# Layer 1 destination logits on the windowed path: three-part bf16 table, bf16 one-hot windows and a new place for the logits matmuls in the PE loop

A Trainium2 kernel in raw Bass, reviewed for correctness before it was run.

## The reference

~~~python
import numpy as np
import jax
import jax.numpy as jnp
def _softmax(x, axis=-1):
    return jax.nn.softmax(x, axis=axis)
def _gelu(x):
    return jax.nn.gelu(x, approximate=True)
def _silu(x):
    return jax.nn.silu(x)
def _sigmoid(x):
    return jax.nn.sigmoid(x)
def _layernorm(x, axis=-1, eps=1e-05):
    m = jnp.mean(x, axis=axis, keepdims=True)
    v = jnp.var(x, axis=axis, keepdims=True)
    return (x - m) / jnp.sqrt(v + eps)
def _scatter_add(tgt, idx, src, axis=0):
    return tgt.at[idx].add(src)
def _segment_sum(src, seg, n):
    return jax.ops.segment_sum(src, seg, n)
kernel_name = 'mk_gnn_preln_d2_gnn_r32_623a99'
def setup_inputs(seed: int=0):
    np.random.seed(seed)
    _w = jnp.asarray
    def _rec_inputs():
        import jax
        import jax.numpy as jnp
        _gk = jax.random.key(seed)
        x = -0.000202 + 1 * jax.random.normal(jax.random.fold_in(_gk, 1), (3125, 64), jnp.float32)
        _s = jax.random.randint(jax.random.fold_in(_gk, 2), (50000,), 0, 3125, jnp.int32)
        _d = jax.random.randint(jax.random.fold_in(_gk, 3), (50000,), 0, 3125, jnp.int32)
        _loop = jnp.arange(3125, dtype=jnp.int32)
        src = jnp.concatenate([_s, _d, _loop])
        dst = jnp.concatenate([_d, _s, _loop])
        _o = jnp.argsort(dst, stable=True)
        src = src[_o]
        dst = dst[_o]
        edge_attr_64 = -8.16379e-05 + 0.999858 * jax.random.normal(jax.random.fold_in(_gk, 12), (103125, 64), jnp.float32)
        edge_weight = jax.random.uniform(jax.random.fold_in(_gk, 13), (103125,), jnp.float32, 0.0, 0.0625)
        return (x, src, dst, edge_attr_64, edge_weight)
    x, src, dst, edge_attr_64, edge_weight = _rec_inputs()
    def _L0_gnn_setup():
        import jax, jax.numpy as jnp
        import numpy as np
        N = 3125
        E = 50000
        DN = 64
        DE = 64
        def _w(k, shape):
            fan_in = shape[0]
            return jax.random.normal(k, shape, dtype=jnp.float32) / np.sqrt(fan_in)
        key = jax.random.key(seed)
        ks = jax.random.split(key, 12)
        x = jax.random.normal(ks[0], (N, DN), dtype=jnp.float32)
        e = jax.random.normal(ks[1], (E, DE), dtype=jnp.float32)
        senders = jax.random.randint(ks[2], (E,), 0, N)
        receivers = jax.random.randint(ks[3], (E,), 0, N)
        return {'x': x, 'e': e, 'senders': senders, 'receivers': receivers, 'We1': _w(ks[4], (DE + 2 * DN, DE)), 'be1': jnp.zeros((DE,), jnp.float32), 'We2': _w(ks[5], (DE, DE)), 'be2': jnp.zeros((DE,), jnp.float32), 'We3': _w(ks[6], (DE, DE)), 'be3': jnp.zeros((DE,), jnp.float32), 'Wn1': _w(ks[7], (DN + DE, DN)), 'bn1': jnp.zeros((DN,), jnp.float32), 'Wn2': _w(ks[8], (DN, DN)), 'bn2': jnp.zeros((DN,), jnp.float32), 'Wn3': _w(ks[9], (DN, DN)), 'bn3': jnp.zeros((DN,), jnp.float32)}
    _L0_gnn_all = _L0_gnn_setup()
    _L0_gnn_in = {k: v for k, v in _L0_gnn_all.items() if k in ('We1', 'be1', 'We2', 'be2', 'We3', 'be3', 'Wn1', 'bn1', 'Wn2', 'bn2', 'Wn3', 'bn3')}
    del _L0_gnn_all
    def _L1_gnn_setup():
        import jax, jax.numpy as jnp
        import numpy as np
        V = 3125
        C = 64
        D = 64
        W = 8
        DEG = 16
        E = V * DEG
        key = jax.random.key(seed)
        k = jax.random.split(key, 6)
        data = jax.random.normal(k[0], (V, C), dtype=jnp.float32)
        edge_src = jnp.repeat(jnp.arange(V, dtype=jnp.int32), DEG)
        edge_dst = jax.random.randint(k[1], (E,), 0, V, dtype=jnp.int32)
        edge_vals = jnp.full((E,), 1.0 / DEG, dtype=jnp.float32)
        var_u = 0.1 * jax.random.normal(k[2], (C, W), dtype=jnp.float32)
        var_c = 0.1 * jax.random.normal(k[3], (W,), dtype=jnp.float32)
        var_w = 0.1 * jax.random.normal(k[4], (W, C, D), dtype=jnp.float32)
        var_b = 0.1 * jax.random.normal(k[5], (D,), dtype=jnp.float32)
        return {'data': data, 'edge_src': edge_src, 'edge_dst': edge_dst, 'edge_vals': edge_vals, 'var_u': var_u, 'var_c': var_c, 'var_w': var_w, 'var_b': var_b}
    _L1_gnn_all = _L1_gnn_setup()
    _L1_gnn_in = {k: v for k, v in _L1_gnn_all.items() if k in ('var_u', 'var_c', 'var_w', 'var_b')}
    del _L1_gnn_all
    return {'x': x, 'src': src, 'dst': dst, 'edge_attr_64': edge_attr_64, 'edge_weight': edge_weight, 'L0_gnn_We1': _L0_gnn_in['We1'], 'L0_gnn_be1': _L0_gnn_in['be1'], 'L0_gnn_We2': _L0_gnn_in['We2'], 'L0_gnn_be2': _L0_gnn_in['be2'], 'L0_gnn_We3': _L0_gnn_in['We3'], 'L0_gnn_be3': _L0_gnn_in['be3'], 'L0_gnn_Wn1': _L0_gnn_in['Wn1'], 'L0_gnn_bn1': _L0_gnn_in['bn1'], 'L0_gnn_Wn2': _L0_gnn_in['Wn2'], 'L0_gnn_bn2': _L0_gnn_in['bn2'], 'L0_gnn_Wn3': _L0_gnn_in['Wn3'], 'L0_gnn_bn3': _L0_gnn_in['bn3'], 'L1_gnn_var_u': _L1_gnn_in['var_u'], 'L1_gnn_var_c': _L1_gnn_in['var_c'], 'L1_gnn_var_w': _L1_gnn_in['var_w'], 'L1_gnn_var_b': _L1_gnn_in['var_b']}
def reference(x, src, dst, edge_attr_64, edge_weight, L0_gnn_We1, L0_gnn_be1, L0_gnn_We2, L0_gnn_be2, L0_gnn_We3, L0_gnn_be3, L0_gnn_Wn1, L0_gnn_bn1, L0_gnn_Wn2, L0_gnn_bn2, L0_gnn_Wn3, L0_gnn_bn3, L1_gnn_var_u, L1_gnn_var_c, L1_gnn_var_w, L1_gnn_var_b):
    import jax
    import jax.numpy as jnp
    def _L0_gnn_ref(x, e, senders, receivers, We1, be1, We2, be2, We3, be3, Wn1, bn1, Wn2, bn2, Wn3, bn3):
        import jax, jax.numpy as jnp
        import numpy as np
        N = 3125
        E = 50000
        DN = 64
        DE = 64
        def _w(k, shape):
            fan_in = shape[0]
            return jax.random.normal(k, shape, dtype=jnp.float32) / np.sqrt(fan_in)
        h = jnp.concatenate([e, x[senders], x[receivers]], axis=-1)
        h = jax.nn.relu(h @ We1 + be1)
        h = jax.nn.relu(h @ We2 + be2)
        e_new = h @ We3 + be3
        agg = jax.ops.segment_sum(e_new, receivers, num_segments=N)
        g = jnp.concatenate([x, agg], axis=-1)
        g = jax.nn.relu(g @ Wn1 + bn1)
        g = jax.nn.relu(g @ Wn2 + bn2)
        x_new = g @ Wn3 + bn3
        return x_new
    def _L1_gnn_ref(data, edge_src, edge_dst, edge_vals, var_u, var_c, var_w, var_b):
        import jax, jax.numpy as jnp
        import numpy as np
        V = 3125
        C = 64
        D = 64
        W = 8
        DEG = 16
        E = V * DEG
        num_v = data.shape[0]
        x_u = data @ var_u
        x_v = data @ -var_u
        logits = x_u[edge_src] + x_v[edge_dst] + var_c
        q = jax.nn.softmax(logits, axis=-1)
        x_sep = data[edge_dst] * edge_vals[:, None]
        y = jnp.zeros((num_v, var_w.shape[-1]), dtype=data.dtype)
        for m in range(var_c.shape[0]):
            agg = jax.ops.segment_sum(q[:, m:m + 1] * x_sep, edge_src, num_segments=num_v)
            y = y + agg @ var_w[m]
        return y + var_b
    h = jnp.maximum(_layernorm(x, axis=-1), 0.0)
    x = x + _L0_gnn_ref(h, edge_attr_64, src, dst, L0_gnn_We1, L0_gnn_be1, L0_gnn_We2, L0_gnn_be2, L0_gnn_We3, L0_gnn_be3, L0_gnn_Wn1, L0_gnn_bn1, L0_gnn_Wn2, L0_gnn_bn2, L0_gnn_Wn3, L0_gnn_bn3)
    h = jnp.maximum(_layernorm(x, axis=-1), 0.0)
    x = x + _L1_gnn_ref(h, src, dst, edge_weight, L1_gnn_var_u, L1_gnn_var_c, L1_gnn_var_w, L1_gnn_var_b)
    return x
_drawn_inputs = setup_inputs
def setup_inputs(seed=0):
    import zlib
    import numpy as np
    out = dict(_drawn_inputs(seed))
    spreads = {'L0_gnn_be1': (0.0, 0.1),
     'L0_gnn_be2': (0.0, 0.1),
     'L0_gnn_be3': (0.0, 0.1),
     'L0_gnn_bn1': (0.0, 0.683),
     'L0_gnn_bn2': (0.0, 0.678),
     'L0_gnn_bn3': (0.0, 0.378)}
    factors = {'edge_weight': 8.0, 'L1_gnn_var_u': 8.0, 'L1_gnn_var_c': 8.0, 'L1_gnn_var_b': 2.732}
    for name, (base, spread) in spreads.items():
        noise = np.random.default_rng([zlib.crc32(name.encode()), seed]).standard_normal(out[name].shape)
        drawn = base * np.exp(spread * noise) if base else spread * noise
        out[name] = jnp.asarray(drawn.astype(out[name].dtype))
    for name, factor in factors.items():
        out[name] = (out[name] * factor).astype(out[name].dtype)
    return out
~~~

## The kernel before

This version passed the check below.

Parts that the change does not touch are left out, as marked.

~~~python
from contextlib import ExitStack
import concourse.bass as bass
from concourse import mybir
F32 = mybir.dt.float32
I32 = mybir.dt.int32
BF16 = mybir.dt.bfloat16
ALU = mybir.AluOpType
ACT = mybir.ActivationFunctionType
AX_X = mybir.AxisListType.X
N = 3125
E = 103125
D = 64
M = 8
P = 125
NB = N // P
NT = E // P
TG = 3
NG = NT // TG
GE = TG * P
PAIRS = NG // 2
TRASH = N
ROWS = N + P
IC = 75
NIC = NT // IC
DC = D + 1
ZC = M * D
RB = 4
TURNS = NG // RB
WG = 64
WT = 16
CB = 4
NCH = -(-NB // CB)
CW = CB * P
EPS = 1e-5
ROUND = 1.5 * 2.0 ** 23
PARTS = 3
TW = 256
def chunk_blocks(c):
    return range(c * CB, min(NB, c * CB + CB))
def chunk_cols(c):
    return c * CW, min(N, c * CW + CW)
def build_gnn(nc, a, out):
    tA = nc.dram_tensor("table_src", (N, D), F32, kind="Internal").ap()
    tB = nc.dram_tensor("table_dst", (N, D), F32, kind="Internal").ap()
    tU = nc.dram_tensor("table_logit_src", (N, M), F32, kind="Internal").ap()
    tV = nc.dram_tensor("table_logit_dst", (N, M), F32, kind="Internal").ap()
    tZ = nc.dram_tensor("table_value_dst", (N * M, D), F32, kind="Internal").ap()
    tLo = nc.dram_tensor("sources_mod_p", (E,), BF16, kind="Internal").ap()
    tZrow = tZ.rearrange("(n m) f -> n (m f)", m=M)
    sum0 = [nc.dram_tensor(f"sum0_{q}", (ROWS, DC), F32, kind="Internal").ap() for q in range(TG)]
    sum1 = [nc.dram_tensor(f"sum1_{q}", (ROWS, D), F32, kind="Internal").ap() for q in range(TG)]
    with ExitStack() as ctx:
        def sb(name, shape, dt=F32):
            return ctx.enter_context(nc.sbuf_tensor(name, shape, dt))
        def sem(name):
            return ctx.enter_context(nc.semaphore(name))
        pair = [ctx.enter_context(nc.psum_tensor(f"banks{k}", [128, 1024], F32)) for k in range(4)]
        bank = [pair[k // 2][:, k % 2 * 512:(k % 2 + 1) * 512] for k in range(8)]
        ident = sb("ident", [128, 128])
        tri = sb("tri", [P, P])
        trash = sb("trash", [P, 1])
        w_ab = sb("w_ab", [DC, 2 * D])
        w_ex = sb("w_ex", [128, D])
# ... lines 64 to 73 left out
        ones = sb("ones", [1, P])
        iota_g = sb("iota_g", [P, WG])
        part = sb("part", [P, 1])
        src_i = sb("src_i", [P, NT + RB * TG], I32)
# ... lines 78 to 82 left out
        base = sb("base", [P, NT])
        base_p = sb("base_p", [P, NG])
        rel_g = sb("rel_g", [P, NT])
        rel_t = sb("rel_t", [P, NT])
# ... lines 87 to 107 left out
        zrow = sb("zrow", [P, 2, ZC])
        vrow = sb("vrow", [P, NB, M])
        urow = sb("urow", [P, NB, M])
        X = sb("X", [128, RB, TG, 2 * D])
        Y = sb("Y", [P, 2, TG, D])
        XT = sb("XT", [128, RB, GE])
        H1 = sb("H1", [DC, RB, GE])
        H2 = sb("H2", [P, RB, TG, DC])
        KB = sb("KB", [P, RB, GE], I32)
        S = sb("S", [P, RB, TG, P])
        SL = sb("SL", [P, 2, TG, P])
        dd = sb("dd", [P, 4, TG])
        C = sb("C", [P, 2, TG, DC])
        C1 = sb("C1", [P, RB, TG, D])
        slot_s = sb("slot_s", [P, RB, TG], I32)
        slot_d = sb("slot_d", [P, 2, TG], I32)
        slot_c = sb("slot_c", [P, RB, TG], I32)
        U = sb("U", [P, RB, TG, M])
        V = sb("V", [P, 2, TG, M])
        Z = sb("Z", [P, 2, TG, ZC])
        zero = Z[:].rearrange("p j q f -> p (j q f)")[:, 0:(NB + 1) * DC].rearrange("p (b f) -> p b f", f=DC)
        KBT = sb("KBT", [WG, RB, GE], I32)
        OT = sb("OT", [WG, RB, GE])
        BW = sb("BW", [WG, RB, D])
        VW = sb("VW", [WG, RB, M])
        L = sb("L", [P, RB, TG, M])
        EX = sb("EX", [P, RB, TG, M])
        r4 = sb("r4", [P, 4, TG])
        r8 = sb("r8", [P, TG, NB])
        abf = ab[:].rearrange("p b f -> p (b f)")
        LOB = abf[:, 0:RB * GE // 2].bitcast(BF16).rearrange("p (j e) -> p j e", j=RB)
        TM = abf[:, RB * GE // 2:RB * GE // 2 + TG * NB * M].rearrange("p (q h m) -> p q h m", q=TG, m=M)
        u_at = RB * GE // 2 + TG * NB * M
        u_parts = abf[:, u_at:u_at + PARTS * NB * M // 2].bitcast(BF16).rearrange("p (k n) -> p k n", k=PARTS)
        u_rest = abf[:, u_at + PARTS * NB * M // 2:u_at + PARTS * NB * M // 2 + NB * M]
        hi_raw = ab[0:IC].rearrange("p b f -> p (b f)")[:, 0:NT // IC * P]
        smf = sm[0:IC].rearrange("p q b f -> p (q b f)")
        lo_at = 3 * NT // IC * P
        lo_bf = smf[:, lo_at:lo_at + (NT // IC * P + 1) // 2].bitcast(BF16)[:, 0:NT // IC * P].rearrange(
            "p (c e) -> p c e", e=P)
        OLT = H2[:].rearrange("p j q f -> p (j q f)")[:, 0:RB * GE // 2].bitcast(BF16).rearrange(
            "p (j e) -> p j e", j=RB)
        HM = r8[:]
        flat = Z[:].rearrange("p j q f -> p (j q f)")
        at_oe, at_oh, at_end = RB * TG * WT * M, RB * TG * (WT * M + WG), RB * TG * (WT * M + WG + WT)
        Q = flat[:, 0:at_oe].rearrange("p (j q n m) -> p j q n m", j=RB, q=TG, m=M)
        OE = flat[:, at_oe:at_oh].rearrange("p (j q n) -> p j q n", j=RB, q=TG)
        OH = flat[:, at_oh:at_end].rearrange("p (j q n) -> p j q n", j=RB, q=TG)
        ZW = X[:, :, :, 0:D]
        R = XT
        weights_in = sem("weights_in")
# ... lines 159 to 177 left out
        sp_go = sem("sp_go")
        sum_dve, sum_pe, sum_act = sem("sum_dve"), sem("sum_pe"), sem("sum_act")
        sums1_in = sem("sums1_in")
        sT_ready = sem("sT_ready")
        flag_ready = sem("flag_ready")
        win_dve = sem("win_dve")
        win_pe = sem("win_pe")
        x_load = [sem(f"x_load{j}") for j in range(RB)]
        kbt_load = [[sem(f"kbt_load{l}_{j}") for j in range(RB)] for l in range(2)]
        kb_load = [[sem(f"kb_load{l}_{j}") for j in range(RB)] for l in range(2)]
        bw_load = [sem(f"bw_load{j}") for j in range(RB)]
        zw_load = [sem(f"zw_load{j}") for j in range(RB)]
        f_T, f_XT, f_OT, f_h1, f_H1, f_h2, f_H2, f_OE, f_seg, f_acc, f_dd, f_chain, f_SL, f_cnt = (
            sem(f"f_{n}") for n in ("T", "XT", "OT", "h1", "H1", "h2", "H2", "OE", "seg", "acc", "dd", "chain", "SL", "cnt"))
        lo_out = sem("lo_out")
        lo_load = [sem(f"lo_load{j}") for j in range(RB)]
        u_HM, u_log, u_max, u_sum, u_rec, u_scale, u_head, u_OH = (
            sem(f"u_{n}") for n in ("HM", "log", "max", "sum", "rec", "scale", "head", "OH"))
        u_OLT, u_cand, u_TM, u_sel = sem("u_OLT"), sem("u_cand"), sem("u_TM"), sem("u_sel")
        u_OT, u_V, u_S, u_L, u_EX, u_Q, u_R, u_RS, u_C, u_CS = (
            sem(f"u_{n}") for n in ("OT", "V", "S", "L", "EX", "Q", "R", "RS", "C", "CS"))
        slots_ready = [sem(f"slots_ready{l}") for l in range(2)]
        dve_g = [sem(f"dve_group{l}") for l in range(2)]
        act_g = [sem(f"act_group{l}") for l in range(2)]
        pe_g = [sem(f"pe_group{l}") for l in range(2)]
        D0_S, D0_SL, D0_CNT, D0_ONE, D0_OFF, D0_MUL, D0_IDX, D0_SUM, D0_C, DVE0 = *range(1, 10), 9
        A0_XT, A0_H1, A0_H2, ACT0 = 1, 2, 3, 3
        P0_T, P0_H1, P0_H2, P0_C, PE0 = 1, 2, 3, 4, 4
        (D1_S, D1_SL, D1_CNT, D1_ONE, D1_OFF, D1_MUL, D1_IDX, D1_LOG, D1_MAX, D1_SUB, D1_SUM, D1_REC, D1_QS,
         D1_QW, D1_Z, D1_C, DVE1) = *range(1, 17), 16
        A1_EXP, ACT1 = 1, 1
        P1_C, PE1 = 1, 1
        class Steps:
            def __init__(self):
                self.n, self.at = 0, {}
            def add(self, *names):
                for name in names:
                    self.n += 1
                    self.at[name] = self.n
        dv, ac, pe_ = Steps(), Steps(), Steps()
        dv.add("rawf", "hi1", "hi2", "hi3", "lo", "ones0", "ones2", "onesH1", "onesH2", "neg_u", "pads", "padd", "w_ex")
        for k in range(6):
            dv.add(("turned", k), ("turned_f", k))
        dv.add("sh1", "sh2", "sh3")
        dv.add("mean", "xc", "sq", "var", "rstd", "norm", "relu")
        for c in range(NCH):
            dv.add(("ab", c))
        for c in range(NCH):
            dv.add(("agg", c))
        for c in range(NCH):
            dv.add(("x1", c))
        dv.add("mean'", "xc'", "sq'", "var'", "rstd'", "norm'", "relu'")
        for b in range(NB):
            dv.add(("z", b), ("u", b))
        dv.add("u1", "r1", "u2", "r2", "u3", "y01", "y012", "yx", "y")
        ac.add("std")
        for c in range(NCH):
            ac.add(("hT", c))
        for c in range(NCH):
            ac.add(("g1", c))
        for c in range(NCH):
            ac.add(("g2", c))
        ac.add("std'")
        for c in range(NCH):
            ac.add(("h'T", c))
        for k in range(6):
            pe_.add(("turn", k))
        for c in range(NCH):
            pe_.add(("hT", c))
        for c in range(NCH):
# ... lines 248 to 255 left out
        def done_dve(eng, name):
            eng.wait_ge(dve_step, dv.at[name])
        def done_act(eng, name):
            eng.wait_ge(act_step, ac.at[name])
        def done_pe(eng, name):
            eng.wait_ge(pe_step, pe_.at[name])
        DEPTH = 6
# ... lines 263 to 282 left out
        edge_in = a["edge_attr_64"]
        nodes = "(b p) f -> p b f"
        WIN_SPAN = 20
        WL = 19
        block = ctx.enter_context(nc.Block())
        @block.sync
        def _(sp):
            sp.dma_start(rawi[:, 0], a["src"].rearrange("(c q p) -> q c p", q=IC, p=P)).then_inc(idx_in, 16)
            sp.dma_start(rawi[:, 1], a["dst"].rearrange("(c q p) -> q c p", q=IC, p=P)).then_inc(idx_in, 16)
            sp.dma_start(raw[:, 2], a["edge_weight"].rearrange("(c q p) -> q c p", q=IC, p=P)).then_inc(idx_in, 16)
            sp.dma_start(x[:], a["x"].rearrange(nodes, p=P)).then_inc(x_in, 16)
            We1 = a["L0_gnn_We1"]
            loads = [
# ... lines 296 to 312 left out
            for q in range(TG):
                sp.dma_start(sum0[q].rearrange(nodes, p=P), zero).then_inc(zero_out, 16)
                sp.dma_start(sum1[q].rearrange(nodes, p=P), zero[:, :, 0:D]).then_inc(zero_out, 16)
            done_dve(sp, "lo")
            sp.dma_start(tLo.rearrange("(c q p) -> q c p", q=IC, p=P), lo_bf).then_inc(lo_out, 16)
            done_dve(sp, ("ab", NCH - 1))
            sp.dma_start(tA.rearrange(nodes, p=P), ab[:, :, 0:D]).then_inc(table_out, 16)
            sp.dma_start(tB.rearrange(nodes, p=P), ab[:, :, D:2 * D]).then_inc(table_out, 16)
            flag_ = load_flag(sp)
            with sp.If(flag_):
                def rows0w(t, j):
                    g = RB * t + j
                    done(sp, f_T, t, j, RB)
                    sp.dma_start(X[0:P, j, :, 0:D], edge_in[bass.ds(g * GE, GE), :].rearrange("(q p) f -> p q f", p=P)
                                 ).then_inc(x_load[j], 16)
                    done(sp, f_OT, t, j, RB)
                    sp.sem_inc(sp_go, 1)
                    sp.dma_start(KBT[:, j, :], a["dst"][bass.ds(g * GE, GE)].partition_broadcast(WG)
                                 ).then_inc(kbt_load[0][j], 16)
                    done(sp, f_h1, t, j, RB)
                    sp.sem_inc(sp_go, 1)
                    first = sp.value_load(base_gi[0:1, bass.ds(g, 1)], min_val=0, max_val=N - WG)
                    sp.dma_start(BW[:, j, :], tB[bass.ds(first, WG), :]).then_inc(bw_load[j], 16)
                sp.wait_ge(table_out, 32)
                over_groups(sp, lambda t, j: back(rows0w, t, j, 0))
            with sp.Else():
                def rows0(i, j):
                    g = 2 * i + j
                    sp.wait_ge(pe_g[0], g * PE0 + P0_T)
                    sp.wait_ge(dve_g[0], g * DVE0 + D0_S)
                    sp.dma_start(X[0:P, j, :, 0:D], edge_in[bass.ds(g * GE, GE), :].rearrange("(q p) f -> p q f", p=P)
                                 ).then_inc(rows_in[0][j], 16)
                    sp.dma_start(KB[:, j, :], a["dst"][bass.ds(g * GE, GE)].partition_broadcast(P)
                                 ).then_inc(rows_in[0][j], 16)
                with sp.Fori(0, PAIRS) as i:
                    rows0(i, 0)
                    rows0(i, 1)
                rows0(PAIRS, 0)
                for q in range(TG):
                    sp.wait_ge(scat[0][q], 16 * NG)
                for q in range(TG):
                    sp.dma_start(sm[:, q], sum0[q][0:N, :].rearrange(nodes, p=P)).then_inc(sums_in, 16)
            for b in range(NB):
                done_dve(sp, ("u", b))
                sp.dma_start(tZrow[b * P:(b + 1) * P, :], zrow[:, b % 2, :]).then_inc(z_out[b % 2], 16)
            sp.dma_start(tU.rearrange(nodes, p=P), urow[:]).then_inc(table_out, 16)
            sp.dma_start(tV.rearrange(nodes, p=P), vrow[:]).then_inc(table_out, 16)
            flag_ = load_flag(sp)
            with sp.If(flag_):
                def rows1w(t, j):
                    g = RB * t + j
                    done(sp, u_V, t, j, RB)
                    sp.sem_inc(sp_go, 1)
                    first = sp.value_load(base_gi[0:1, bass.ds(g, 1)], min_val=0, max_val=N - WG)
                    sp.dma_start(VW[:, j, :], tV[bass.ds(first, WG), :]).then_inc(bw_load[j], 16)
                def rows1z(t, j):
                    g = RB * t + j
                    done(sp, u_C, t, j, RB)
                    sp.sem_inc(sp_go, 1)
                    for q in range(TG):
                        first = sp.value_load(base_ti[0:1, bass.ds(g * TG + q, 1)], min_val=0, max_val=N - WT)
                        sp.dma_start(ZW[:, j, q, :], tZ[bass.ds(first * M, WT * M), :]).then_inc(zw_load[j], 16)
                sp.wait_ge(table_out, 64)
                sp.wait_ge(z_out[0], 16 * (NB - NB // 2))
                sp.wait_ge(z_out[1], 16 * (NB // 2))
                def body1w(t, j):
                    back(rows1w, t, j, 0)
                    back(rows1z, t, j, 3)
                over_groups(sp, body1w)
            with sp.Else():
                def rows1(i, j):
                    g = 2 * i + j
                    sp.wait_ge(dve_g[1], g * DVE1 + D1_S)
                    sp.dma_start(KB[:, j, :], a["src"][bass.ds(g * GE, GE)].partition_broadcast(P)
                                 ).then_inc(rows_in[1][j], 16)
                with sp.Fori(0, PAIRS) as i:
                    rows1(i, 0)
                    rows1(i, 1)
                rows1(PAIRS, 0)
            for q in range(TG):
                sp.wait_ge(scat[1][q], 16 * NG)
            for q in range(TG):
                sp.dma_start(sm[:, q, :, 0:D], sum1[q][0:N, :].rearrange(nodes, p=P)).then_inc(sums1_in, 16)
            done_dve(sp, "y")
            sp.dma_start(out.rearrange(nodes, p=P), h[:]).then_inc(y_out, 16)
            sp.wait_ge(y_out, 16)
        @block.gpsimd
        def _(pool):
# ... lines 401 to 412 left out
            pool.iota(trash[:], [[0, 1]], base=TRASH, channel_multiplier=1,
                      allow_small_or_imprecise_dtypes=True).then_inc(const_ready, 1)
            pool.iota(part[:], [[0, 1]], base=0, channel_multiplier=1,
                      allow_small_or_imprecise_dtypes=True).then_inc(const_ready, 1)
            pool.iota(iota_g[:], [[1, WG]], base=0, channel_multiplier=0,
                      allow_small_or_imprecise_dtypes=True).then_inc(const_ready, 1)
            def gathers0w(t, j):
                done(pool, slots_ready[0], t, j)
                pool.sem_inc(pool_go, 1)
                for q in range(TG):
                    pool.indirect_dma_start(X[0:P, j, q, D:2 * D], None, tA,
                                            bass.IndirectOffsetOnAxis(ap=slot_s[:, j, q:q + 1], axis=0)
                                            ).then_inc(gat_a[0][j][q], 16)
            def scatters1w(t, j):
                done(pool, u_CS, t, j)
                for q in range(TG):
                    pool.wait_ge(scat[1][q], 16 * (RB * t + j))
                    pool.sem_inc(retired[1], 1)
                    pool.indirect_dma_start(sum1[q], bass.IndirectOffsetOnAxis(ap=slot_c[:, j, q:q + 1], axis=0),
                                            C1[:, j, q, :], None, compute_op=ALU.add).then_inc(scat[1][q], 16)
            def body1w(t, j):
                back(scatters1w, t, j, 5)
            def gathers(l, i, j):
# ... lines 436 to 438 left out
                for q in range(TG):
                    to_a = X[0:P, j, q, D:2 * D] if l == 0 else U[:, j, q, :]
                    to_b = Y[:, j, q, :] if l == 0 else Z[:, j, q, :]
                    pool.indirect_dma_start(to_a, None, tA if l == 0 else tU,
                                            bass.IndirectOffsetOnAxis(ap=slot_s[:, j, q:q + 1], axis=0)
                                            ).then_inc(gat_a[l][j][q], 16)
                    pool.indirect_dma_start(to_b, None, tB if l == 0 else tZrow,
                                            bass.IndirectOffsetOnAxis(ap=slot_d[:, j, q:q + 1], axis=0)
                                            ).then_inc(gat_b[l][j][q], 16)
                    if l == 1:
                        pool.indirect_dma_start(V[:, j, q, :], None, tV,
                                                bass.IndirectOffsetOnAxis(ap=slot_d[:, j, q:q + 1], axis=0)
                                                ).then_inc(gat_v[j][q], 16)
            def scatters(l, i, j):
# ... lines 453 to 486 left out
        def _(act):
# ... lines 488 to 490 left out
            def slots(l, i, j):
                g = 2 * i + j
                act.copy(slot_s[:, j, :], src_i[:, bass.ds(g * TG, TG)])
                act.copy(slot_d[:, j, :], dst_i[:, bass.ds(g * TG, TG)]).then_inc(slots_ready[l], 1)
            norm_std("std", "var")
            for c in range(NCH):
# ... lines 497 to 499 left out
            def group0(i, j):
                g = 2 * i + j
                act.wait_ge(pe_g[0], (g + 2) * PE0 + P0_T)
                act.copy(XT[:, j, :], bank[j % 2][:, 0:GE]).then_inc(act_g[0], 1)
                slots(0, i + 1, j)
                act.wait_ge(pe_g[0], (g + 2) * PE0 + P0_H1)
                act.activation(H1[0:D, j, :], bank[2 + j % 2][0:D, 0:GE], ACT.Relu).then_inc(act_g[0], 1)
                act.wait_ge(pe_g[0], (g + 2) * PE0 + P0_H2)
                act.activation(H2[:, j, :, 0:D], bank[4 + j % 2][0:P, 0:TG * D].rearrange("p (q f) -> p q f", q=TG),
# ... lines 509 to 513 left out
            def slots_w(l, t, j):
                act.copy(slot_s[:, j, :], src_i[:, bass.ds((RB * t + j) * TG, TG)]).then_inc(slots_ready[l], 1)
            def turned_w(t, j):
                done(act, f_T, t, j)
                done(act, f_h1, t, j, RB)
                act.copy(XT[:, j, :], bank[j % 2][:, 0:GE]).then_inc(f_XT, 1)
                slots_w(0, t + 1, j)
            def hidden1_w(t, j):
                done(act, f_h1, t, j)
                done(act, f_h2, t, j, RB)
                act.activation(H1[0:D, j, :], bank[2 + j % 2][0:D, 0:GE], ACT.Relu).then_inc(f_H1, 1)
            def hidden2_w(t, j):
                done(act, f_h2, t, j)
# ... lines 527 to 578 left out
            def reduced_w(t, j):
                done(act, u_R, t, j)
                done(act, u_C, t, j, RB)
                act.copy(R[:, j, :], bank[2 + j % 2][:, 0:GE]).then_inc(u_RS, 1)
            def combined_w(t, j):
                g = RB * t + j
# ... lines 585 to 588 left out
            def rows1_w(t, j):
                at = bass.ds((RB * t + j) * GE, GE)
                done(act, u_OT, t, j, RB)
                act.dma_start(KBT[:, j, :], a["dst"][at].partition_broadcast(WG)).then_inc(kbt_load[1][j], 16)
                done(act, u_S, t, j, RB)
                act.dma_start(KB[:, j, :], a["src"][at].partition_broadcast(P)).then_inc(kb_load[1][j], 16)
# ... lines 595 to 617 left out
        def _(dve):
# ... lines 619 to 716 left out
            def equal_rows(l, i, j, keys):
# ... lines 718 to 729 left out
                dve.wait_ge(s, base + D0_CNT)
                dve.tensor_scalar(dd[:, 1], dd[:, 0], 1.0, None, ALU.min).then_inc(s, 1)
                dve.tensor_scalar(dd[:, 2], kf, -1.0, trash[:, 0:1], ALU.mult, ALU.add).then_inc(s, 1)
                dve.wait_ge(s, base + D0_OFF)
# ... lines 734 to 758 left out
            def add_window(t, j):
# ... lines 760 to 762 left out
                to = sT[:, bass.ds(first, WG)]
                dve.tensor_tensor(to, to, bank[6 + j % 2][0:DC, 0:WG], ALU.add).then_inc(f_acc, 1)
            def same_before(t, j):
                g = RB * t + j
# ... lines 767 to 773 left out
            def count_before(t, j):
                g = RB * t + j
                done(dve, f_SL, t, j)
                dve.tensor_reduce(counts[:, bass.ds(g * TG, TG)], SL[:, j % 2], AX_X, ALU.add).then_inc(f_cnt, 1)
            def body0w(t, j):
                back(window_t, t, j, 0)
# ... lines 780 to 784 left out
            with dve.If(flag_):
# ... lines 786 to 788 left out
                dve.wait_ge(f_cnt, NG)
                dve.tensor_scalar(counts[:], counts[:], 1.0, None, ALU.min).then_inc(f_chain, 1)
                dve.tensor_scalar(base[:], src_f[:], -1.0, trash[:, 0:1], ALU.mult, ALU.add).then_inc(f_chain, 1)
                dve.wait_ge(f_chain, 2)
# ... lines 793 to 815 left out
            for b in range(NB):
# ... lines 817 to 820 left out
                dve.tensor_copy(urow[:, b, :], bank[2 * (b % 2) + 1][0:P, M:2 * M])
                step(dve.tensor_copy(vrow[:, b, :], bank[2 * (b % 2) + 1][0:P, 0:M]))
            def group1(i, j):
                g = 2 * i + j
# ... lines 825 to 834 left out
                dve.tensor_tensor(L[:, j], L[:, j], r4[:, 0].unsqueeze(2).to_broadcast([P, TG, M]),
                                  ALU.subtract).then_inc(s, 1)
                dve.wait_ge(act_g[1], (g + 2) * ACT1 + A1_EXP)
                dve.tensor_reduce(r4[:, 1], EX[:, j], AX_X, ALU.add).then_inc(s, 1)
                dve.wait_ge(s, base + D1_SUM)
                dve.reciprocal(r4[:, 2], r4[:, 1]).then_inc(s, 1)
                dve.wait_ge(s, base + D1_REC)
                dve.tensor_tensor(r4[:, 3], r4[:, 2], wgt[:, bass.ds(g * TG, TG)], ALU.mult).then_inc(s, 1)
                dve.wait_ge(s, base + D1_QS)
                dve.tensor_tensor(EX[:, j], EX[:, j], r4[:, 3].unsqueeze(2).to_broadcast([P, TG, M]),
                                  ALU.mult).then_inc(s, 1)
                dve.wait_ge(s, base + D1_QW)
                for q in range(TG):
                    zq = Z[:, j, q, 0:M * D].rearrange("p (m f) -> p m f", m=M)
                    last = dve.tensor_tensor(zq, zq, EX[:, j, q].unsqueeze(2).to_broadcast([P, M, D]), ALU.mult)
                last.then_inc(s, 1)
                dve.wait_ge(pe_g[1], (g + 2) * PE1 + P1_C)
                dve.tensor_copy(C1[:, j], bank[6 + j % 2][0:P, 0:TG * D].rearrange("p (q f) -> p q f", q=TG)
                                ).then_inc(s, 1)
            done_dve(dve, ("u", NB - 1))
            of_u = urow[:].rearrange("p b m -> p (b m)")
            step(dve.tensor_copy(u_parts[:, 0, :], of_u))
            done_dve(dve, "u1")
            step(dve.tensor_tensor(u_rest, of_u, u_parts[:, 0, :], ALU.subtract))
            done_dve(dve, "r1")
            step(dve.tensor_copy(u_parts[:, 1, :], u_rest))
            done_dve(dve, "u2")
            step(dve.tensor_tensor(u_rest, u_rest, u_parts[:, 1, :], ALU.subtract))
            done_dve(dve, "r2")
            step(dve.tensor_copy(u_parts[:, 2, :], u_rest))
            def window1_t(t, j):
                dve.wait_ge(kbt_load[1][j], (t + 1) * 16)
                done(dve, u_V, t, j, RB)
                dve.tensor_scalar(OT[:, j, :], KBT[:, j, :], base_p[0:WG, bass.ds(RB * t + j, 1)], None,
                                  ALU.is_equal).then_inc(u_OT, 1)
            def sources_t(t, j):
                dve.wait_ge(lo_load[j], (t + 1) * 16)
                done(dve, u_cand, t, j, RB)
                dve.tensor_scalar(OLT[:, j, :], LOB[:, j, :], part[:, 0:1], None, ALU.is_equal).then_inc(u_OLT, 1)
            def block_mask(t, j):
                done(dve, u_TM, t, j, 1)
                dve.tensor_tensor(HM, iota_g[:, 0:NB].unsqueeze(1).to_broadcast([P, TG, NB]),
                                  src_hi[:, bass.ds((RB * t + j) * TG, TG)].unsqueeze(2).to_broadcast([P, TG, NB]),
                                  ALU.is_equal).then_inc(u_HM, 1)
            def choose(t, j):
                done(dve, u_HM, t, j)
                done(dve, u_cand, t, j)
                done(dve, u_sel, t, j, 1)
                cand = pair[3 * (j % 2)][0:P, 0:TG * TW].rearrange("p (q n) -> p q n", q=TG)[:, :, 0:NB * M]
# ... lines 884 to 888 left out
            def same_source(t, j):
                kf = src_f[:, bass.ds((RB * t + j) * TG, TG)]
                dve.wait_ge(kb_load[1][j], (t + 1) * 16)
                done(dve, u_R, t, j, RB)
# ... lines 893 to 903 left out
            def logits_less_max(t, j):
                done(dve, u_max, t, j)
                dve.tensor_tensor(L[:, j], L[:, j], r4[:, 0].unsqueeze(2).to_broadcast([P, TG, M]),
                                  ALU.subtract).then_inc(u_L, 1)
            def exp_sums(t, j):
                done(dve, u_EX, t, j)
# ... lines 910 to 913 left out
            def edge_scales(t, j):
                done(dve, u_rec, t, j)
                dve.tensor_tensor(r4[:, 3], r4[:, 2], wgt[:, bass.ds((RB * t + j) * TG, TG)],
                                  ALU.mult).then_inc(u_scale, 1)
            def head_weights(t, j):
# ... lines 919 to 921 left out
            def tile_window(t, j):
                done(dve, u_Q, t, j, RB)
                dve.tensor_tensor(OH[:, j], iota_g[:, 0:WT].unsqueeze(1).to_broadcast([P, TG, WT]),
                                  rel_t[:, bass.ds((RB * t + j) * TG, TG)].unsqueeze(2).to_broadcast([P, TG, WT]),
                                  ALU.is_equal).then_inc(u_OH, 1)
            def window_weights(t, j):
# ... lines 928 to 965 left out
        def _(pe):
# ... lines 967 to 1001 left out
            def group0(i, j):
# ... lines 1003 to 1008 left out
                pe.wait_ge(act_g[0], (g + 2) * ACT0 + A0_XT)
                pe.matmul(bank[2 + j % 2][0:D, 0:GE], w_ex[:], XT[:, j, :], start=True, stop=True).then_inc(pe_g[0], 1)
                pe.wait_ge(act_g[0], (g + 2) * ACT0 + A0_H1)
                for q in range(TG):
# ... lines 1013 to 1028 left out
            def layer1_w(t, j):
                done(pe, f_OT, t, j)
                pe.wait_ge(bw_load[j], (t + 1) * 16)
                done(pe, f_XT, t, j)
                done(pe, f_H1, t, j, 2)
# ... lines 1034 to 1043 left out
            def segment_w(t, j):
# ... lines 1045 to 1047 left out
                for q in range(TG):
                    last = pe.matmul(bank[6 + j % 2][0:DC, 0:WG], H2[:, j, q, :], OE[:, j, q, :],
                                     start=(q == 0), stop=(q == TG - 1))
                last.then_inc(f_seg, 1)
# ... lines 1052 to 1072 left out
            for c in range(NCH):
                lo, hi = chunk_cols(c)
                if c >= 2:
                    done_dve(pe, ("agg", c - 2))
                pe.matmul(bank[2 + c % 2][0:D, 0:hi - lo], w3[:], sT[:, lo:hi], start=True, stop=True
                          ).then_inc(pe_step, 1)
            done_dve(pe, ("agg", NCH - 1))
            for c in range(NCH):
                lo, hi = chunk_cols(c)
                if c >= 2:
                    done_act(pe, ("g1", c - 2))
                pe.matmul(bank[c % 2][0:D, 0:hi - lo], wn1h[:], hT[:, lo:hi], start=True, stop=False)
                pe.matmul(bank[c % 2][0:D, 0:hi - lo], wn1a[:], nT2[0:D, lo:hi], start=False, stop=True
                          ).then_inc(pe_step, 1)
            done_act(pe, ("g1", NCH - 1))
            for c in range(NCH):
                lo, hi = chunk_cols(c)
                if c >= 2:
                    done_act(pe, ("g2", c - 2))
                pe.matmul(bank[c % 2][0:D, 0:hi - lo], wn2[:], hT[:, lo:hi], start=True, stop=True
                          ).then_inc(pe_step, 1)
            done_act(pe, ("g2", NCH - 1))
            for c in range(NCH):
                if c >= 2:
                    done_dve(pe, ("x1", c - 2))
                for n, b in enumerate(chunk_blocks(c)):
                    last = pe.matmul(bank[4 + c % 2][0:P, n * D:(n + 1) * D], nT2[:, b * P:(b + 1) * P], wn3[:],
                                     start=True, stop=True)
                last.then_inc(pe_step, 1)
            done_dve(pe, "relu'")
            turn_nodes("h'T", lambda b: h[:, b, :], D, "h'T")
            done_act(pe, ("h'T", NCH - 1))
            for b in range(NB):
                if b >= 2:
                    done_dve(pe, ("u", b - 2))
                pe.matmul(bank[2 * (b % 2)][0:P, :], hT[0:D, b * P:(b + 1) * P],
                          w_z[:].rearrange("c m d -> c (m d)"), start=True, stop=True)
                pe.matmul(bank[2 * (b % 2) + 1][0:P, 0:2 * M], hT[:, b * P:(b + 1) * P], w_u[:],
                          start=True, stop=True).then_inc(pe_step, 1)
            done_dve(pe, ("u", NB - 1))
            def group1(i, j):
                g = 2 * i + j
                pe.wait_ge(dve_g[1], (g + 2) * DVE1 + D1_Z)
                for q in range(TG):
                    for m in range(M):
                        last = pe.matmul(bank[6 + j % 2][0:P, q * D:(q + 1) * D], S[:, j, q, :],
                                         Z[:, j, q, m * D:(m + 1) * D], start=(m == 0), stop=(m == M - 1))
                last.then_inc(pe_g[1], 1)
            def logits_w(t, j):
                done(pe, u_OT, t, j)
                pe.wait_ge(bw_load[j], (NG - j + RB - 1) // RB * 16 + (t + 1) * 16)
                done(pe, u_log, t, j, 1)
                for q in range(TG):
                    last = pe.matmul(bank[4][0:P, q * M:(q + 1) * M],
                                     OT[:, j, q * P:(q + 1) * P], VW[:, j, :], start=True, stop=True)
                last.then_inc(u_V, 1)
            def candidates_w(t, j):
                done(pe, u_OLT, t, j)
                done(pe, u_TM, t, j, 2)
                for q in range(TG):
                    for k in range(PARTS):
                        last = pe.matmul(pair[3 * (j % 2)][0:P, q * TW:q * TW + NB * M],
                                         OLT[:, j, q * P:(q + 1) * P], u_parts[:, k, :],
                                         start=(k == 0), stop=(k == PARTS - 1))
                last.then_inc(u_cand, 1)
            def reduce_w(t, j):
                done(pe, u_Q, t, j)
                done(pe, u_S, t, j)
                done(pe, u_RS, t, j, 2)
                for q in range(TG):
                    last = pe.matmul(bank[2 + j % 2][:, q * P:(q + 1) * P], Q[:, j, q].rearrange("p n m -> p (n m)"),
                                     S[:, j, q, :], start=True, stop=True)
                last.then_inc(u_R, 1)
            def combine_w(t, j):
                done(pe, u_RS, t, j)
                pe.wait_ge(zw_load[j], (t + 1) * 16 * TG)
                done(pe, u_CS, t, j, 1)
                for q in range(TG):
                    last = pe.matmul(bank[5][0:P, q * D:(q + 1) * D], R[:, j, q * P:(q + 1) * P],
                                     ZW[:, j, q, :], start=True, stop=True)
                last.then_inc(u_C, 1)
            def body1w(t, j):
                back(candidates_w, t, j, 0)
                back(reduce_w, t, j, 4)
                back(combine_w, t, j, 5)
                back(logits_w, t, j, 0)
            flag_ = load_flag(pe)
            with pe.If(flag_):
                done_dve(pe, "u3")
                over_groups(pe, body1w)
            with pe.Else():
                with pe.Fori(0, PAIRS) as i:
                    group1(i, 0)
                    group1(i, 1)
                group1(PAIRS, 0)
NAMES = ["x", "src", "dst", "edge_attr_64", "edge_weight", "L0_gnn_We1", "L0_gnn_be1", "L0_gnn_We2", "L0_gnn_be2",
         "L0_gnn_We3", "L0_gnn_be3", "L0_gnn_Wn1", "L0_gnn_bn1", "L0_gnn_Wn2", "L0_gnn_bn2", "L0_gnn_Wn3",
         "L0_gnn_bn3", "L1_gnn_var_u", "L1_gnn_var_c", "L1_gnn_var_w", "L1_gnn_var_b"]
def kernel(**inputs):
    import numpy as _np
    import concourse.bacc as _bacc
# ... lines 1174 to 1177 left out
    for name in NAMES:
        v = _np.ascontiguousarray(inputs[name])
        arrays[f"in_{name}"] = v
        aps[name] = nc.dram_tensor(f"in_{name}", v.shape, _mybir.dt.from_np(v.dtype), kind="ExternalInput").ap()
    out = nc.dram_tensor("out_0", (N, D), _mybir.dt.float32, kind="ExternalOutput").ap()
# ... lines 1183 to 1186 left out
~~~

## The change

The windowed layer 1 path computes each edge's destination logit as a one-hot matmul over a 64-row window, in fp32. The change splits the destination logits into three bf16 parts whose sum restores the fp32 value and stores them in a DRAM table `tV3`. It loads windows of that table, builds the one-hot in bf16 and accumulates three bf16 matmuls per tile in PSUM. The logits matmuls move to the head of the PE body with a lag of one group, so the tensor engine runs cheaper bf16 work at the same accuracy.

~~~diff
--- before.py
+++ after.py
@@ -44,8 +44,9 @@
     tB = nc.dram_tensor("table_dst", (N, D), F32, kind="Internal").ap()
     tU = nc.dram_tensor("table_logit_src", (N, M), F32, kind="Internal").ap()
     tV = nc.dram_tensor("table_logit_dst", (N, M), F32, kind="Internal").ap()
     tZ = nc.dram_tensor("table_value_dst", (N * M, D), F32, kind="Internal").ap()
+    tV3 = nc.dram_tensor("table_logit_dst_parts", (N, PARTS * M), BF16, kind="Internal").ap()
     tLo = nc.dram_tensor("sources_mod_p", (E,), BF16, kind="Internal").ap()
     tZrow = tZ.rearrange("(n m) f -> n (m f)", m=M)
     sum0 = [nc.dram_tensor(f"sum0_{q}", (ROWS, DC), F32, kind="Internal").ap() for q in range(TG)]
     sum1 = [nc.dram_tensor(f"sum1_{q}", (ROWS, D), F32, kind="Internal").ap() for q in range(TG)]
@@ -128,9 +129,9 @@
         zero = Z[:].rearrange("p j q f -> p (j q f)")[:, 0:(NB + 1) * DC].rearrange("p (b f) -> p b f", f=DC)
         KBT = sb("KBT", [WG, RB, GE], I32)
         OT = sb("OT", [WG, RB, GE])
         BW = sb("BW", [WG, RB, D])
-        VW = sb("VW", [WG, RB, M])
+        VW = sb("VW", [WG, RB, PARTS, M], BF16)
         L = sb("L", [P, RB, TG, M])
         EX = sb("EX", [P, RB, TG, M])
         r4 = sb("r4", [P, 4, TG])
         r8 = sb("r8", [P, TG, NB])
@@ -139,8 +140,11 @@
         TM = abf[:, RB * GE // 2:RB * GE // 2 + TG * NB * M].rearrange("p (q h m) -> p q h m", q=TG, m=M)
         u_at = RB * GE // 2 + TG * NB * M
         u_parts = abf[:, u_at:u_at + PARTS * NB * M // 2].bitcast(BF16).rearrange("p (k n) -> p k n", k=PARTS)
         u_rest = abf[:, u_at + PARTS * NB * M // 2:u_at + PARTS * NB * M // 2 + NB * M]
+        v_at = u_at + PARTS * NB * M // 2 + NB * M
+        v_parts = abf[:, v_at:v_at + PARTS * NB * M // 2].bitcast(BF16).rearrange("p (b k m) -> p b k m", k=PARTS, m=M)
+        OT1 = OT[:].rearrange("n j e -> n (j e)")[:, 0:RB * GE // 2].bitcast(BF16).rearrange("n (j e) -> n j e", j=RB)
         hi_raw = ab[0:IC].rearrange("p b f -> p (b f)")[:, 0:NT // IC * P]
         smf = sm[0:IC].rearrange("p q b f -> p (q b f)")
         lo_at = 3 * NT // IC * P
         lo_bf = smf[:, lo_at:lo_at + (NT // IC * P + 1) // 2].bitcast(BF16)[:, 0:NT // IC * P].rearrange(
@@ -189,8 +193,9 @@
         zw_load = [sem(f"zw_load{j}") for j in range(RB)]
         f_T, f_XT, f_OT, f_h1, f_H1, f_h2, f_H2, f_OE, f_seg, f_acc, f_dd, f_chain, f_SL, f_cnt = (
             sem(f"f_{n}") for n in ("T", "XT", "OT", "h1", "H1", "h2", "H2", "OE", "seg", "acc", "dd", "chain", "SL", "cnt"))
         lo_out = sem("lo_out")
+        v3_out = sem("v3_out")
         lo_load = [sem(f"lo_load{j}") for j in range(RB)]
         u_HM, u_log, u_max, u_sum, u_rec, u_scale, u_head, u_OH = (
             sem(f"u_{n}") for n in ("HM", "log", "max", "sum", "rec", "scale", "head", "OH"))
         u_OLT, u_cand, u_TM, u_sel = sem("u_OLT"), sem("u_cand"), sem("u_TM"), sem("u_sel")
@@ -228,9 +233,9 @@
             dv.add(("x1", c))
         dv.add("mean'", "xc'", "sq'", "var'", "rstd'", "norm'", "relu'")
         for b in range(NB):
             dv.add(("z", b), ("u", b))
-        dv.add("u1", "r1", "u2", "r2", "u3", "y01", "y012", "yx", "y")
+        dv.add("v1", "vr1", "v2", "vr2", "v3", "u1", "r1", "u2", "r2", "u3", "y01", "y012", "yx", "y")
         ac.add("std")
         for c in range(NCH):
             ac.add(("hT", c))
         for c in range(NCH):
@@ -356,24 +361,27 @@
                 done_dve(sp, ("u", b))
                 sp.dma_start(tZrow[b * P:(b + 1) * P, :], zrow[:, b % 2, :]).then_inc(z_out[b % 2], 16)
             sp.dma_start(tU.rearrange(nodes, p=P), urow[:]).then_inc(table_out, 16)
             sp.dma_start(tV.rearrange(nodes, p=P), vrow[:]).then_inc(table_out, 16)
+            done_dve(sp, "v3")
+            sp.dma_start(tV3.rearrange(nodes, p=P), v_parts.rearrange("p b k m -> p b (k m)")).then_inc(v3_out, 16)
             flag_ = load_flag(sp)
             with sp.If(flag_):
                 def rows1w(t, j):
                     g = RB * t + j
                     done(sp, u_V, t, j, RB)
                     sp.sem_inc(sp_go, 1)
                     first = sp.value_load(base_gi[0:1, bass.ds(g, 1)], min_val=0, max_val=N - WG)
-                    sp.dma_start(VW[:, j, :], tV[bass.ds(first, WG), :]).then_inc(bw_load[j], 16)
+                    sp.dma_start(VW[:, j].rearrange("n k m -> n (k m)"), tV3[bass.ds(first, WG), :]).then_inc(bw_load[j], 16)
                 def rows1z(t, j):
                     g = RB * t + j
                     done(sp, u_C, t, j, RB)
                     sp.sem_inc(sp_go, 1)
                     for q in range(TG):
                         first = sp.value_load(base_ti[0:1, bass.ds(g * TG + q, 1)], min_val=0, max_val=N - WT)
                         sp.dma_start(ZW[:, j, q, :], tZ[bass.ds(first * M, WT * M), :]).then_inc(zw_load[j], 16)
                 sp.wait_ge(table_out, 64)
+                sp.wait_ge(v3_out, 16)
                 sp.wait_ge(z_out[0], 16 * (NB - NB // 2))
                 sp.wait_ge(z_out[1], 16 * (NB // 2))
                 def body1w(t, j):
                     back(rows1w, t, j, 0)
@@ -850,8 +858,19 @@
                 last.then_inc(s, 1)
                 dve.wait_ge(pe_g[1], (g + 2) * PE1 + P1_C)
                 dve.tensor_copy(C1[:, j], bank[6 + j % 2][0:P, 0:TG * D].rearrange("p (q f) -> p q f", q=TG)
                                 ).then_inc(s, 1)
+            rest = u_rest.rearrange("p (b m) -> p b m", m=M)
+            step(dve.tensor_copy(v_parts[:, :, 0, :], vrow[:]))
+            done_dve(dve, "v1")
+            step(dve.tensor_tensor(rest, vrow[:], v_parts[:, :, 0, :], ALU.subtract))
+            done_dve(dve, "vr1")
+            step(dve.tensor_copy(v_parts[:, :, 1, :], rest))
+            done_dve(dve, "v2")
+            step(dve.tensor_tensor(rest, rest, v_parts[:, :, 1, :], ALU.subtract))
+            done_dve(dve, "vr2")
+            step(dve.tensor_copy(v_parts[:, :, 2, :], rest))
+            done_dve(dve, "v3")
             done_dve(dve, ("u", NB - 1))
             of_u = urow[:].rearrange("p b m -> p (b m)")
             step(dve.tensor_copy(u_parts[:, 0, :], of_u))
             done_dve(dve, "u1")
@@ -864,9 +883,9 @@
             step(dve.tensor_copy(u_parts[:, 2, :], u_rest))
             def window1_t(t, j):
                 dve.wait_ge(kbt_load[1][j], (t + 1) * 16)
                 done(dve, u_V, t, j, RB)
-                dve.tensor_scalar(OT[:, j, :], KBT[:, j, :], base_p[0:WG, bass.ds(RB * t + j, 1)], None,
+                dve.tensor_scalar(OT1[:, j, :], KBT[:, j, :], base_p[0:WG, bass.ds(RB * t + j, 1)], None,
                                   ALU.is_equal).then_inc(u_OT, 1)
             def sources_t(t, j):
                 dve.wait_ge(lo_load[j], (t + 1) * 16)
                 done(dve, u_cand, t, j, RB)
@@ -1122,10 +1141,11 @@
                 done(pe, u_OT, t, j)
                 pe.wait_ge(bw_load[j], (NG - j + RB - 1) // RB * 16 + (t + 1) * 16)
                 done(pe, u_log, t, j, 1)
                 for q in range(TG):
-                    last = pe.matmul(bank[4][0:P, q * M:(q + 1) * M],
-                                     OT[:, j, q * P:(q + 1) * P], VW[:, j, :], start=True, stop=True)
+                    for k in range(PARTS):
+                        last = pe.matmul(bank[4][0:P, q * M:(q + 1) * M], OT1[:, j, q * P:(q + 1) * P],
+                                         VW[:, j, k, :], start=(k == 0), stop=(k == PARTS - 1))
                 last.then_inc(u_V, 1)
             def candidates_w(t, j):
                 done(pe, u_OLT, t, j)
                 done(pe, u_TM, t, j, 2)
@@ -1151,12 +1171,12 @@
                     last = pe.matmul(bank[5][0:P, q * D:(q + 1) * D], R[:, j, q * P:(q + 1) * P],
                                      ZW[:, j, q, :], start=True, stop=True)
                 last.then_inc(u_C, 1)
             def body1w(t, j):
+                back(logits_w, t, j, 1)
                 back(candidates_w, t, j, 0)
                 back(reduce_w, t, j, 4)
                 back(combine_w, t, j, 5)
-                back(logits_w, t, j, 0)
             flag_ = load_flag(pe)
             with pe.If(flag_):
                 done_dve(pe, "u3")
                 over_groups(pe, body1w)
~~~

## The check

The check is the build for the chip, then a run in the instruction-level simulator with its race detector on. The run must end, and the outputs must be finite and agree with the reference within bounds. The ways it can end:

A. it passes
B. a data race: two accesses to the same memory (SBUF, PSUM or DRAM) that nothing orders, a PSUM bank conflict among them
C. a semaphore race: a wait that different increments can meet, or an increment or clear that is not ordered with a wait and can change what the wait sees
D. deadlock or hang: instructions wait on each other for ever, whether the build finds the cycle, the simulator stops, or the run times out
E. NaN or inf turns up in an output or on the way
F. wrong values: finite, but they differ from the reference by more than the check allows
G. a read of memory that was never written or still holds another tile's data, or an access out of bounds
H. the build refuses the kernel: no space, an operand or instruction that the hardware rules do not allow, or a check of the builder such as low-precision accumulation
I. the chip stops the program with an error

## The review, before the run

**Order of the new DVE chain (least trusted).** The block loop ends with `step(dve.tensor_copy(vrow[:, b, :], bank[2 * (b % 2) + 1][0:P, 0:M]))`. Only the definition of `group1` follows, so the next executed instruction is `step(dve.tensor_copy(v_parts[:, :, 0, :], vrow[:]))`. It reads all 25 blocks of `vrow`.

- Before the change, the first reader after the loop came behind `done_dve(dve, ("u", NB - 1))`. That wait now stands after the whole v chain, behind `done_dve(dve, "v3")`, where it holds nothing back.
- PE's `done_dve(pe, ("u", b - 2))`, with DVE waiting on PE for each block, can order blocks 0 to 22 through PE. Nothing comparable covers blocks 23 and 24. The block 24 copy is the instruction directly in front of the read.
- Issue order on one engine is not enough. The Trainium skill's VectorE page says that the DRAIN does not make a same-engine read-after-write safe, and that the tail of a just-written tile was read stale.
- The file agrees: `done_dve(dve, "u1")`, `dve.wait_ge(s, base + D1_SUM)` and `dve.wait_ge(f_chain, 2)` all guard DVE reading its own output. `vr1` reads `vrow` only after `v1` has completed, so it is covered. `v1` is not.

**Rest of the chain.** The `vr1`, `v2`, `vr2` and `v3` steps each wait for the one before. `u_rest` is shared with the u chain, and `done_dve(dve, "v3")` comes before its reuse. Names in `dv.add` follow code order, so step numbers match. SP waits for `v3` before it reads `v_parts`.

**Space in `ab`.** In fp32 words, LOB is 0–750, TM 750–1350, `u_parts` 1350–1650, `u_rest` 1650–1850 and `v_parts` 1850–2150. The `tA` and `tB` stores imply 25 × 128 = 3200 words, so it fits. Those stores read `ab` long before, and layer 0's `table_out` wait orders them, as it already did for `u_parts`.

**`tV3` and `VW`.** The store is [125, 25, 24] on both sides with no cast. SP waits `v3_out` at 16 before any window load. Each load is 64 rows of 24 bf16, and `done(sp, u_V, t, j, RB)` protects the slot's last reader. The PE threshold on `bw_load[j]` counts 69, 69, 69 and 68 layer 0 loads plus one per turn. That is still right, because one DMA per group remains. `VW` grows by 64 bytes per partition, and semaphores by one.

**`OT1`.** 750 words give 1500 bf16, which is four slots of 375. All of it lies over layer 0's `OT[0:2]`, whose PE reads finished before the node phases. Reuse inside layer 1 waits `u_V` with lag RB. `OLT` already uses the same odd-length bf16 layout.

**PSUM bank 4.** For each `q`, three matmuls run in sequence with `start=(k == 0)` and `stop=(k == PARTS - 1)`. No second group is open, so a later start clears bits without harming finished columns. `done(pe, u_log, t, j, 1)` protects the DVE read. Candidates use banks 0, 1, 6 and 7, reduce uses 2 and 3, and combine uses 5.

**PE order and deadlock.** The old stream was cand(g), reduce(g−4), combine(g−5), logits(g), cand(g+1). The new body starts with logits(g−1), so logits(g) still falls between combine(g−5) and cand(g+1). This is a rotation with no new wait cycle. Lag 1 lies inside the lags already used, and slot and turn are shifted together.

**Numerics.** Three bf16 parts carry about 24 significant bits, the one-hot is exact and PSUM accumulates in fp32. The accuracy is enough.

**Build.** Both matmul operands are bf16 on partitions 0–63, and the mixed fp32/bf16 subtract has precedent in `r1`. SBUF headroom is not visible, but 64 bytes is little.

The one suspicion left open is `v1` reading `vrow` straight behind its writer. It lies ahead of the windowed branch, so it runs whatever the flag is. The race detector should report it.

Chances: A 9%, B 81%, C 1%, D 2%, E 1%, F 2%, G 1%, H 2%, I 1%.

Forecast: B

## The result

The version failed with a data race.

~~~text
RaceCondition: Single-core race (core 0)
READ(vrow) without proper synchronization with prior op WRITE(vrow) which is DVE instruction #2088, but this READ is only synchronized with DVE instructions through #2085.
Prior Instruction I-4429 : DVE TensorCopy out=[dt.float32@vrow_set+184:[[200, 125], [1, 8]]] in=[dt.float32@banks1_set+512:[[1024, 125], [1, 8]]]  update:S[dve_step]++1
Current Instruction I-4435 : DVE TensorCopy out=[dt.bfloat16@ab_set+3700:[[6400, 125], [24, 25], [1, 8]]] in=[dt.float32@vrow_set:[[200, 125], [1, 200]]]  update:S[dve_step]++1
~~~

## The repair

A later version passed the same check. Against the failing version:

~~~diff
--- before.py
+++ after.py
@@ -854,29 +854,29 @@
                 dve.wait_ge(s, base + D1_QW)
                 for q in range(TG):
                     zq = Z[:, j, q, 0:M * D].rearrange("p (m f) -> p m f", m=M)
                     last = dve.tensor_tensor(zq, zq, EX[:, j, q].unsqueeze(2).to_broadcast([P, M, D]), ALU.mult)
                 last.then_inc(s, 1)
                 dve.wait_ge(pe_g[1], (g + 2) * PE1 + P1_C)
                 dve.tensor_copy(C1[:, j], bank[6 + j % 2][0:P, 0:TG * D].rearrange("p (q f) -> p q f", q=TG)
                                 ).then_inc(s, 1)
             rest = u_rest.rearrange("p (b m) -> p b m", m=M)
+            done_dve(dve, ("u", NB - 1))
             step(dve.tensor_copy(v_parts[:, :, 0, :], vrow[:]))
             done_dve(dve, "v1")
             step(dve.tensor_tensor(rest, vrow[:], v_parts[:, :, 0, :], ALU.subtract))
             done_dve(dve, "vr1")
             step(dve.tensor_copy(v_parts[:, :, 1, :], rest))
             done_dve(dve, "v2")
             step(dve.tensor_tensor(rest, rest, v_parts[:, :, 1, :], ALU.subtract))
             done_dve(dve, "vr2")
             step(dve.tensor_copy(v_parts[:, :, 2, :], rest))
             done_dve(dve, "v3")
-            done_dve(dve, ("u", NB - 1))
             of_u = urow[:].rearrange("p b m -> p (b m)")
             step(dve.tensor_copy(u_parts[:, 0, :], of_u))
             done_dve(dve, "u1")
             step(dve.tensor_tensor(u_rest, of_u, u_parts[:, 0, :], ALU.subtract))
             done_dve(dve, "r1")
             step(dve.tensor_copy(u_parts[:, 1, :], u_rest))
             done_dve(dve, "u2")
             step(dve.tensor_tensor(u_rest, u_rest, u_parts[:, 1, :], ALU.subtract))
             done_dve(dve, "r2")
~~~

## Which parts matter

Each of these was run through the same check:

- only the part of the repair at lines 863 to 863 (from `step(dve.tensor_copy(v_parts[:, :, 0, :], vrow[:]))`) of the failing version: passed the check
- only the part of the repair at lines 873 to 873 (from `done_dve(dve, ("u", NB - 1))`) of the failing version: failed with a data race, as before

## Why

**The fault.** The change puts a new chain of DVE instructions between the block loop and the wait that used to close it. The loop's last instruction is `step(dve.tensor_copy(vrow[:, b, :], bank[2 * (b % 2) + 1][0:P, 0:M]))`. The next DVE instruction to run is now `step(dve.tensor_copy(v_parts[:, :, 0, :], vrow[:]))`, which reads every block of `vrow`. The wait `done_dve(dve, ("u", NB - 1))` stands only after `done_dve(dve, "v3")`, too late to order that read.

**The message, by numbers.**

- The write goes to `vrow_set+184`. A block is `M` = 8 columns, so 184 / 8 = 23: this is block 23 of 0 to 24. Its source is `banks1_set+512`, the second half of `pair[1]`, which is bank 3 and fits an odd block.
- The read covers `[1, 200]`, all 25 blocks. It writes at `ab_set+3700` in bf16 elements, which is fp32 word 1850, the value of `v_at`. So it is the `v1` copy.
- The read is synchronized through #2085, and the write is #2088. The difference of three fits three DVE copies per block: one for `zrow`, one for `urow`, one for `vrow`. The `zrow` copy is among the lines left out. On that count #2085 is the `vrow` copy of block 22.
- Block 22 is where the indirect ordering ends. PE runs `done_dve(pe, ("u", b - 2))` before the matmuls of block b. For b = 24 that is block 22. DVE waits for those matmuls before it copies block 24, so it learns of its own completions up to block 22 and no further.

Block 24's write comes after block 23's and has no more ordering, so the same gap covers it. The tool prints one pair only.

**The repair.** The line that cures it is `done_dve(dve, ("u", NB - 1))` placed before the `v1` copy. It makes DVE wait until `dve_step` reaches the number of the last block's step, so every write to `vrow` has completed before the first read. The run of that part alone passed.

The removal of the old wait has nothing to do with the cure. That part alone failed with the same race. The old wait was already met in the failing version, because `v3` has a higher step number on the same semaphore than `("u", NB - 1)`. For the same reason the later reads of `urow` were ordered all along, and `vr1`, which reads `vrow` again, was ordered by `done_dve(dve, "v1")`. Only `v1` was exposed.

This is a real ordering, not a way round the checker: the wait stands between writer and reader on the increment that the writer itself carries.

**What is not settled.** The lines at the head of the block loop are left out, so the count of three copies and DVE's wait on PE are inferred from the code shown and from the message. The values that the failing version would have computed were not run to an end.

## On a chip

It could do harm: the Trainium skill's VectorE page reports stale same-engine reads on trn2 when no semaphore stands between two consecutive DVE instructions, and the copy of block 24 stands directly in front of the `v1` read. Block 23, the one the tool names, has other DVE copies in between, and that page says one intervening instruction removed the effect in its measurements. How much, if anything, would go wrong here is not shown, since the `v1` read reaches block 24 last, after 192 other elements; by the code, `vr1` subtracts from the settled `vrow`, so a stale but ordinary finite value would mostly be made up by the second and third parts.

## The review in hindsight

The review was right in both letter and place. The deciding step was to ask which wait stood in front of the first reader of `vrow` after the loop, and to notice that `done_dve(dve, ("u", NB - 1))` had ended up behind the inserted chain.

It then did not stop at "same engine, no wait". It followed the indirect route through PE and wrote that it "can order blocks 0 to 22 through PE. Nothing comparable covers blocks 23 and 24." The tool's figures agree: block 23 is the first write reported, and ordering reaches three instructions short of it.

It also separated `v1` from `vr1`, which reads the same tensor but is covered. The rest of the change, the `ab` layout, `OT1`, bank 4 and the PE order, it found safe, and the repaired version passed with all of that unaltered. No real flaw stands out.

## What to carry to other kernels

When instructions are inserted at the head of a sequence, check whether the wait that guarded the old first reader now stands behind the new one. Treat a read of the same engine's own output as needing a semaphore; the Trainium skill's VectorE page says the DRAIN between DVE instructions does not make it safe. If ordering comes back through another engine, count how far it reaches: a lag of two blocks leaves the last two writes uncovered once the loop ends.
